# Renaming the semaphore-counter class and its factory method on the memory helper, across all three phases of the decoder-layer kernel

A Trainium2 kernel in raw Bass, reviewed for correctness before it was run.

## The reference

~~~python
import numpy as np
import jax
import jax.numpy as jnp
def _softmax(x, axis=-1):
    return jax.nn.softmax(x, axis=axis)
def _gelu(x):
    return jax.nn.gelu(x, approximate=True)
def _silu(x):
    return jax.nn.silu(x)
def _sigmoid(x):
    return jax.nn.sigmoid(x)
def _layernorm(x, axis=-1, eps=1e-05):
    m = jnp.mean(x, axis=axis, keepdims=True)
    v = jnp.var(x, axis=axis, keepdims=True)
    return (x - m) / jnp.sqrt(v + eps)
def _scatter_add(tgt, idx, src, axis=0):
    return tgt.at[idx].add(src)
def _segment_sum(src, seg, n):
    return jax.ops.segment_sum(src, seg, n)
kernel_name = 'mk_decoder_preln_d1_seqx_r2_47ac77'
def setup_inputs(seed: int=0):
    np.random.seed(seed)
    _w = jnp.asarray
    def _rec_inputs():
        import jax
        import jax.numpy as jnp
        _rk = jax.random.key(seed)
        x = -0.0002928 + 1 * jax.random.normal(jax.random.fold_in(_rk, 1), (16, 224, 512), jnp.float32)
        _lenS = 224 - jax.random.randint(jax.random.fold_in(_rk, 7), (16,), 0, max(1, 224 // 4) + 1, jnp.int32)
        _lenS2 = 750 - jax.random.randint(jax.random.fold_in(_rk, 8), (16,), 0, max(1, 750 // 4) + 1, jnp.int32)
        _ctx_1024P = jax.random.normal(jax.random.fold_in(_rk, 11), (16, 16, 512), jnp.float32)
        _ctx_1024c = jax.random.dirichlet(jax.random.fold_in(_rk, 511), 0.3 * jnp.ones((16,), jnp.float32), (16, 750))
        _ctx_1024t = jnp.einsum('bsk,bkd->bsd', _ctx_1024c, _ctx_1024P)
        _ctx_1024t = _ctx_1024t * jax.lax.rsqrt(jnp.mean(jnp.square(_ctx_1024t)) + 1e-12) * 0.953939
        ctx_1024 = 0.000376506 + 0.999991 * (_ctx_1024t + 0.3 * jax.random.normal(jax.random.fold_in(_rk, 611), (16, 750, 512), jnp.float32))
        _validS = jnp.arange(224)[None, :] < _lenS[:, None]
        _validS2 = jnp.arange(750)[None, :] < _lenS2[:, None]
        _causal = jnp.tril(jnp.ones((224, 224), dtype=bool))
        mask_1x1xSxS2_fk1 = jnp.where(jnp.broadcast_to(_validS2[0:1, None, None, :], (1, 1, 224, 750)), 1.0, 0.0).astype(jnp.float32)
        return (x, ctx_1024, mask_1x1xSxS2_fk1)
    x, ctx_1024, mask_1x1xSxS2_fk1 = _rec_inputs()
    def _L0_attn_setup():
        import jax, jax.numpy as jnp
        import numpy as np
        D_MODEL, D_INNER, D_STATE, D_CONV, DT_RANK = (512, 1024, 16, 4, 64)
        EPS = 1e-05
        def _rmsnorm(x, w):
            x = x.astype(jnp.float32)
            return x * jax.lax.rsqrt(jnp.mean(x * x, axis=-1, keepdims=True) + EPS) * w
        def _mamba_block(residual, norm_w, W_in, conv_w, conv_b, W_x, W_dt, b_dt, A_log, D, W_out):
            B, L, _ = residual.shape
            hidden = _rmsnorm(residual, norm_w)
            residual = residual.astype(jnp.float32)
            xz = hidden @ W_in
            x, z = jnp.split(xz, 2, axis=-1)
            xc = jax.lax.conv_general_dilated(x.transpose(0, 2, 1), conv_w[:, None, :], (1,), [(D_CONV - 1, 0)], dimension_numbers=('NCH', 'OIH', 'NCH'), feature_group_count=D_INNER)
            x = jax.nn.silu((xc + conv_b[None, :, None]).transpose(0, 2, 1))
            x_dbl = x @ W_x
            dt = jax.nn.softplus(x_dbl[..., :DT_RANK] @ W_dt + b_dt)
            Bm = x_dbl[..., DT_RANK:DT_RANK + D_STATE]
            Cm = x_dbl[..., DT_RANK + D_STATE:]
            A = -jnp.exp(A_log)
            def step(h, inp):
                x_t, dt_t, B_t, C_t = inp
                dA = jnp.exp(dt_t[..., None] * A)
                h = dA * h + (dt_t * x_t)[..., None] * B_t[:, None, :]
                y = jnp.einsum('bdn,bn->bd', h, C_t)
                return (h, y)
            h0 = jnp.zeros((B, D_INNER, D_STATE), jnp.float32)
            xs = (x.transpose(1, 0, 2), dt.transpose(1, 0, 2), Bm.transpose(1, 0, 2), Cm.transpose(1, 0, 2))
            _, ys = jax.lax.scan(step, h0, xs)
            y = ys.transpose(1, 0, 2) + x * D
            y = y * jax.nn.silu(z)
            out = y @ W_out
            return residual + out
        key = jax.random.key(seed)
        ks = jax.random.split(key, 10)
        s = 0.02
        residual = jax.random.normal(ks[0], (2, 1024, D_MODEL), dtype=jnp.float32)
        norm_w = jnp.ones((D_MODEL,), jnp.float32)
        W_in = jax.random.normal(ks[1], (D_MODEL, 2 * D_INNER), jnp.float32) * s
        conv_w = jax.random.normal(ks[2], (D_INNER, D_CONV), jnp.float32) * s
        conv_b = jnp.zeros((D_INNER,), jnp.float32)
        W_x = jax.random.normal(ks[3], (D_INNER, DT_RANK + 2 * D_STATE), jnp.float32) * s
        W_dt = jax.random.normal(ks[4], (DT_RANK, D_INNER), jnp.float32) * s
        b_dt = jax.random.uniform(ks[5], (D_INNER,), jnp.float32, -4.0, -2.0)
        A_log = jnp.log(jnp.broadcast_to(jnp.arange(1, D_STATE + 1, dtype=jnp.float32), (D_INNER, D_STATE)))
        D = jnp.ones((D_INNER,), jnp.float32)
        W_out = jax.random.normal(ks[6], (D_INNER, D_MODEL), jnp.float32) * s
        return dict(residual=residual, norm_w=norm_w, W_in=W_in, conv_w=conv_w, conv_b=conv_b, W_x=W_x, W_dt=W_dt, b_dt=b_dt, A_log=A_log, D=D, W_out=W_out)
    _L0_attn_all = _L0_attn_setup()
    _L0_attn_in = {k: v for k, v in _L0_attn_all.items() if k in ('norm_w', 'W_in', 'conv_w', 'conv_b', 'W_x', 'W_dt', 'b_dt', 'A_log', 'D', 'W_out')}
    del _L0_attn_all
    def _L0_xattn_setup():
        import jax, jax.numpy as jnp
        import numpy as np
        D_MODEL = 512
        NUM_HEADS = 16
        DEPTH = D_MODEL // NUM_HEADS
        NEG_INF_SCALE = -1000000000.0
        def _split_heads(x):
            B, S, _ = x.shape
            return x.reshape(B, S, NUM_HEADS, DEPTH).transpose(0, 2, 1, 3)
        key = jax.random.key(seed)
        ks = jax.random.split(key, 12)
        B, S = (2, 1024)
        q = jax.random.normal(ks[0], (B, S, D_MODEL), dtype=jnp.float32)
        k = jax.random.normal(ks[1], (B, S, D_MODEL), dtype=jnp.float32)
        v = jax.random.normal(ks[2], (B, S, D_MODEL), dtype=jnp.float32)
        mask = jnp.triu(jnp.ones((S, S), dtype=jnp.float32), k=1)[None, None]
        scale = 1.0 / np.sqrt(D_MODEL)
        Wq = jax.random.normal(ks[3], (D_MODEL, D_MODEL), dtype=jnp.float32) * scale
        bq = jnp.zeros((D_MODEL,), dtype=jnp.float32)
        Wk = jax.random.normal(ks[4], (D_MODEL, D_MODEL), dtype=jnp.float32) * scale
        bk = jnp.zeros((D_MODEL,), dtype=jnp.float32)
        Wv = jax.random.normal(ks[5], (D_MODEL, D_MODEL), dtype=jnp.float32) * scale
        bv = jnp.zeros((D_MODEL,), dtype=jnp.float32)
        Wo = jax.random.normal(ks[6], (D_MODEL, D_MODEL), dtype=jnp.float32) * scale
        bo = jnp.zeros((D_MODEL,), dtype=jnp.float32)
        return {'v': v, 'k': k, 'q': q, 'mask': mask, 'Wq': Wq, 'bq': bq, 'Wk': Wk, 'bk': bk, 'Wv': Wv, 'bv': bv, 'Wo': Wo, 'bo': bo}
    _L0_xattn_all = _L0_xattn_setup()
    _L0_xattn_in = {k: v for k, v in _L0_xattn_all.items() if k in ('Wq', 'bq', 'Wk', 'bk', 'Wv', 'bv', 'Wo', 'bo')}
    del _L0_xattn_all
    def _L0_ffn_setup():
        import jax, jax.numpy as jnp
        import numpy as np
        def _binarize(w):
            alpha = jax.lax.stop_gradient(jnp.mean(jnp.abs(w), axis=1, keepdims=True))
            bw = alpha * jnp.sign(w)
            return w + jax.lax.stop_gradient(bw - w)
        key = jax.random.key(seed)
        k1, k2, k3, k4, k5 = jax.random.split(key, 5)
        D, H = (512, 2048)
        x = jax.random.normal(k1, (64, 196, D), dtype=jnp.float32)
        w1 = jax.random.normal(k2, (H, D), dtype=jnp.float32) * 0.02
        b1 = jax.random.normal(k3, (H,), dtype=jnp.float32) * 0.02
        w2 = jax.random.normal(k4, (D, H), dtype=jnp.float32) * 0.02
        b2 = jax.random.normal(k5, (D,), dtype=jnp.float32) * 0.02
        return {'x': x, 'w1': w1, 'b1': b1, 'w2': w2, 'b2': b2}
    _L0_ffn_all = _L0_ffn_setup()
    _L0_ffn_in = {k: v for k, v in _L0_ffn_all.items() if k in ('w1', 'b1', 'w2', 'b2')}
    del _L0_ffn_all
    return {'x': x, 'ctx_1024': ctx_1024, 'mask_1x1xSxS2_fk1': mask_1x1xSxS2_fk1, 'L0_attn_norm_w': _L0_attn_in['norm_w'], 'L0_attn_W_in': _L0_attn_in['W_in'], 'L0_attn_conv_w': _L0_attn_in['conv_w'], 'L0_attn_conv_b': _L0_attn_in['conv_b'], 'L0_attn_W_x': _L0_attn_in['W_x'], 'L0_attn_W_dt': _L0_attn_in['W_dt'], 'L0_attn_b_dt': _L0_attn_in['b_dt'], 'L0_attn_A_log': _L0_attn_in['A_log'], 'L0_attn_D': _L0_attn_in['D'], 'L0_attn_W_out': _L0_attn_in['W_out'], 'L0_xattn_Wq': _L0_xattn_in['Wq'], 'L0_xattn_bq': _L0_xattn_in['bq'], 'L0_xattn_Wk': _L0_xattn_in['Wk'], 'L0_xattn_bk': _L0_xattn_in['bk'], 'L0_xattn_Wv': _L0_xattn_in['Wv'], 'L0_xattn_bv': _L0_xattn_in['bv'], 'L0_xattn_Wo': _L0_xattn_in['Wo'], 'L0_xattn_bo': _L0_xattn_in['bo'], 'L0_ffn_w1': _L0_ffn_in['w1'], 'L0_ffn_b1': _L0_ffn_in['b1'], 'L0_ffn_w2': _L0_ffn_in['w2'], 'L0_ffn_b2': _L0_ffn_in['b2']}
def reference(x, ctx_1024, mask_1x1xSxS2_fk1, L0_attn_norm_w, L0_attn_W_in, L0_attn_conv_w, L0_attn_conv_b, L0_attn_W_x, L0_attn_W_dt, L0_attn_b_dt, L0_attn_A_log, L0_attn_D, L0_attn_W_out, L0_xattn_Wq, L0_xattn_bq, L0_xattn_Wk, L0_xattn_bk, L0_xattn_Wv, L0_xattn_bv, L0_xattn_Wo, L0_xattn_bo, L0_ffn_w1, L0_ffn_b1, L0_ffn_w2, L0_ffn_b2):
    import jax
    import jax.numpy as jnp
    def _L0_attn_ref(residual, norm_w, W_in, conv_w, conv_b, W_x, W_dt, b_dt, A_log, D, W_out):
        import jax, jax.numpy as jnp
        import numpy as np
        D_MODEL, D_INNER, D_STATE, D_CONV, DT_RANK = (512, 1024, 16, 4, 64)
        EPS = 1e-05
        def _rmsnorm(x, w):
            x = x.astype(jnp.float32)
            return x * jax.lax.rsqrt(jnp.mean(x * x, axis=-1, keepdims=True) + EPS) * w
        def _mamba_block(residual, norm_w, W_in, conv_w, conv_b, W_x, W_dt, b_dt, A_log, D, W_out):
            B, L, _ = residual.shape
            hidden = _rmsnorm(residual, norm_w)
            residual = residual.astype(jnp.float32)
            xz = hidden @ W_in
            x, z = jnp.split(xz, 2, axis=-1)
            xc = jax.lax.conv_general_dilated(x.transpose(0, 2, 1), conv_w[:, None, :], (1,), [(D_CONV - 1, 0)], dimension_numbers=('NCH', 'OIH', 'NCH'), feature_group_count=D_INNER)
            x = jax.nn.silu((xc + conv_b[None, :, None]).transpose(0, 2, 1))
            x_dbl = x @ W_x
            dt = jax.nn.softplus(x_dbl[..., :DT_RANK] @ W_dt + b_dt)
            Bm = x_dbl[..., DT_RANK:DT_RANK + D_STATE]
            Cm = x_dbl[..., DT_RANK + D_STATE:]
            A = -jnp.exp(A_log)
            def step(h, inp):
                x_t, dt_t, B_t, C_t = inp
                dA = jnp.exp(dt_t[..., None] * A)
                h = dA * h + (dt_t * x_t)[..., None] * B_t[:, None, :]
                y = jnp.einsum('bdn,bn->bd', h, C_t)
                return (h, y)
            h0 = jnp.zeros((B, D_INNER, D_STATE), jnp.float32)
            xs = (x.transpose(1, 0, 2), dt.transpose(1, 0, 2), Bm.transpose(1, 0, 2), Cm.transpose(1, 0, 2))
            _, ys = jax.lax.scan(step, h0, xs)
            y = ys.transpose(1, 0, 2) + x * D
            y = y * jax.nn.silu(z)
            out = y @ W_out
            return residual + out
        return _mamba_block(residual, norm_w, W_in, conv_w, conv_b, W_x, W_dt, b_dt, A_log, D, W_out)
    def _L0_xattn_ref(v, k, q, mask, Wq, bq, Wk, bk, Wv, bv, Wo, bo):
        import jax, jax.numpy as jnp
        import numpy as np
        D_MODEL = 512
        NUM_HEADS = 16
        DEPTH = D_MODEL // NUM_HEADS
        NEG_INF_SCALE = -1000000000.0
        def _split_heads(x):
            B, S, _ = x.shape
            return x.reshape(B, S, NUM_HEADS, DEPTH).transpose(0, 2, 1, 3)
        B, Sq, _ = q.shape
        qh = _split_heads(q @ Wq + bq)
        kh = _split_heads(k @ Wk + bk)
        vh = _split_heads(v @ Wv + bv)
        logits = jnp.einsum('bhqd,bhkd->bhqk', qh, kh) / jnp.sqrt(jnp.asarray(DEPTH, dtype=jnp.float32))
        logits = logits + mask * NEG_INF_SCALE
        attn = jax.nn.softmax(logits, axis=-1)
        out = jnp.einsum('bhqk,bhkd->bhqd', attn, vh)
        out = out.transpose(0, 2, 1, 3).reshape(B, Sq, D_MODEL)
        return out @ Wo + bo
    def _L0_ffn_ref(x, w1, b1, w2, b2):
        import jax, jax.numpy as jnp
        import numpy as np
        def _binarize(w):
            alpha = jax.lax.stop_gradient(jnp.mean(jnp.abs(w), axis=1, keepdims=True))
            bw = alpha * jnp.sign(w)
            return w + jax.lax.stop_gradient(bw - w)
        bw1 = _binarize(w1)
        h = jnp.einsum('bsd,hd->bsh', x, bw1) + b1
        h = jax.nn.gelu(h, approximate=False)
        bw2 = _binarize(w2)
        out = jnp.einsum('bsh,dh->bsd', h, bw2) + b2
        return out
    x = x + _L0_attn_ref(_layernorm(x, axis=-1), L0_attn_norm_w, L0_attn_W_in, L0_attn_conv_w, L0_attn_conv_b, L0_attn_W_x, L0_attn_W_dt, L0_attn_b_dt, L0_attn_A_log, L0_attn_D, L0_attn_W_out)
    x = x + _L0_xattn_ref(ctx_1024, ctx_1024, _layernorm(x, axis=-1), mask_1x1xSxS2_fk1, L0_xattn_Wq, L0_xattn_bq, L0_xattn_Wk, L0_xattn_bk, L0_xattn_Wv, L0_xattn_bv, L0_xattn_Wo, L0_xattn_bo)
    x = x + _L0_ffn_ref(_layernorm(x, axis=-1), L0_ffn_w1, L0_ffn_b1, L0_ffn_w2, L0_ffn_b2)
    return x
_drawn_inputs = setup_inputs
def setup_inputs(seed=0):
    import zlib
    import numpy as np
    out = dict(_drawn_inputs(seed))
    spreads = {'L0_attn_norm_w': (1.0, 0.6),
     'L0_attn_conv_b': (0.0, 0.8),
     'L0_attn_D': (1.0, 0.6),
     'L0_xattn_bq': (0.0, 2.0),
     'L0_xattn_bk': (0.0, 2.0),
     'L0_xattn_bv': (0.0, 2.0),
     'L0_xattn_bo': (0.0, 2.0)}
    factors = {'L0_attn_W_in': 8.0,
     'L0_attn_conv_w': 8.0,
     'L0_attn_W_x': 8.0,
     'L0_attn_W_dt': 8.0,
     'L0_attn_b_dt': 8.0,
     'L0_attn_A_log': 8.0,
     'L0_attn_W_out': 8.0,
     'L0_ffn_b1': 200.0,
     'L0_ffn_b2': 200.0,
     'ctx_1024': 8.0,
     'L0_xattn_Wq': 8.0,
     'L0_xattn_Wk': 8.0,
     'L0_xattn_Wv': 8.0,
     'L0_xattn_Wo': 8.0,
     'L0_ffn_w1': 64.0,
     'L0_ffn_w2': 58.293}
    for name, (base, spread) in spreads.items():
        noise = np.random.default_rng([zlib.crc32(name.encode()), seed]).standard_normal(out[name].shape)
        drawn = base * np.exp(spread * noise) if base else spread * noise
        out[name] = jnp.asarray(drawn.astype(out[name].dtype))
    for name, factor in factors.items():
        out[name] = (out[name] * factor).astype(out[name].dtype)
    return out
~~~

## The kernel before

This version passed the check below.

Parts that the change does not touch are left out, as marked.

~~~python
from contextlib import ExitStack
import numpy as np
import concourse.bass as bass
from concourse import mybir
P = 128
F32 = mybir.dt.float32
F32R = mybir.dt.float32r
ALU = mybir.AluOpType
ACT = mybir.ActivationFunctionType
AX_X = mybir.AxisListType.X
BANK = 512
EPS = 1e-5
NEG_INF_SCALE = -1e9
LOG1P_SMALL = 2.0 ** -8
class Signal:
    def __init__(self, sem):
        self.sem, self.value = sem, 0
    def after(self, instruction, by=1):
        instruction.then_inc(self.sem, by)
        self.value += by
        return self.sem, self.value
def wait(engine, *events):
    for event in events:
        if event is not None:
            engine.wait_ge(*event)
class Memory:
    def __init__(self, nc, stack, prefix):
        self.nc, self.stack, self.prefix = nc, stack, prefix
    def sbuf(self, name, shape, dtype=F32):
        return self.stack.enter_context(self.nc.sbuf_tensor(self.prefix + name, shape, dtype))
    def psum(self, name, shape):
        return self.stack.enter_context(self.nc.psum_tensor(self.prefix + name, shape, F32))
    def signal(self, name):
        return Signal(self.stack.enter_context(self.nc.semaphore(self.prefix + name)))
def newton_rsqrt(dve, done, out, guess, value, tmp):
    wait(dve, done.after(dve.tensor_tensor(tmp, guess, guess, ALU.mult)))
    wait(dve, done.after(dve.tensor_tensor(tmp, tmp, value, ALU.mult)))
    wait(dve, done.after(dve.tensor_scalar(tmp, tmp, -0.5, 1.5, ALU.mult, ALU.add)))
    event = done.after(dve.tensor_tensor(out, tmp, guess, ALU.mult))
    wait(dve, event)
    return event
def mamba_phase(nc, t, x1_dram, bc_dram, mv1, wsum):
    B, L, D = t["x"].shape
    TT = L // 2
    KD = D // P
    DI = t["W_out"].shape[0]
    M = DI // P
    R = t["W_dt"].shape[0]
    N = t["A_log"].shape[1]
    Q = N // 4
    TAPS = t["conv_w"].shape[1]
    PAIRS = M // 2
    SLOTS = 4 * PAIRS
    assert TT <= P and 2 * L <= BANK and R + 2 * N <= P
    pe, act, dve, pool, sp = nc.tensor, nc.scalar, nc.vector, nc.gpsimd, nc.sync
    with ExitStack() as stack:
        mem = Memory(nc, stack, "a_")
        w_in = mem.sbuf("w_in", [P, KD, 2 * DI])
        w_out = mem.sbuf("w_out", [P, M, D])
        w_x = mem.sbuf("w_x", [P, M, R + 2 * N])
        w_dt = mem.sbuf("w_dt", [R, DI])
        a_neg = mem.sbuf("a_neg", [P, M, N])
        norm_w = mem.sbuf("norm_w", [P, KD])
        conv_w = mem.sbuf("conv_w", [P, M, TAPS])
        conv_b = mem.sbuf("conv_b", [P, M])
        b_dt = mem.sbuf("b_dt", [P, M])
        d_skip = mem.sbuf("d_skip", [P, M])
        ident = mem.sbuf("ident", [P, P])
        series_bias = mem.sbuf("series_bias", [P, 1])
        xt = [mem.sbuf(f"xt{i}", [TT, 2, D]) for i in range(3)]
        ln = mem.sbuf("ln", [TT, 2, D])
        stats = mem.sbuf("stats", [TT, 2, 6])
        mv = mem.sbuf("mv", [TT, 2, 2])
        var_eps = mem.sbuf("var_eps", [TT, 2])
        guess = mem.sbuf("guess", [TT, 2])
        logv = mem.sbuf("logv", [TT, 2])
        ntmp = mem.sbuf("ntmp", [TT, 2])
        rstd = mem.sbuf("rstd", [TT, 2])
        ssum = mem.sbuf("ssum", [TT, 2])
        stats1 = mem.sbuf("stats1", [TT, 2, 6])
        hT = mem.sbuf("hT", [P, KD, L])
        square = hT[0:TT].rearrange("p k l -> p (k l)")[:, 0:D]
        conv = mem.sbuf("conv", [P, M, L])
        soft = mem.sbuf("soft", [P, M, L])
        xs = [mem.sbuf(f"xs{i}", [P, M, L]) for i in range(2)]
        zs = [mem.sbuf(f"zs{i}", [P, M, L]) for i in range(2)]
        dt = [mem.sbuf(f"dt{i}", [P, M, L]) for i in range(2)]
        yT = [mem.sbuf(f"yT{i}", [P, M, L]) for i in range(2)]
        piece = [mem.sbuf(f"piece{i}", [P, D]) for i in range(2)]
        xd = mem.sbuf("xd", [R + 2 * N, L])
        bmat = [mem.sbuf(f"bmat{i}", [P, Q, L]) for i in range(2)]
        cmat = [mem.sbuf(f"cmat{i}", [P, Q, L]) for i in range(2)]
        dA = [mem.sbuf(f"dA{i}", [P, 2, Q, L]) for i in range(2)]
        hs = [mem.sbuf(f"hs{i}", [P, 2, Q, L]) for i in range(3)]
        wide = mem.psum("wide", [P, 4, BANK])
        narrow = mem.psum("narrow", [P, 2, BANK])
        yps = mem.psum("yps", [P, 2, BANK])
        S = {n: mem.signal(n) for n in (
            "w", "xin0", "xin1", "xin2", "xout0", "xout1", "xout2", "piece0", "piece1", "bcst", "bc0", "bc1",
            "const", "dve", "act", "pool", "hT_ps", "wide_ps", "xd_ps", "y_ps", "o_ps",
            "dA", "dbx", "u", "scan", "hc", "evac", "xs_done", "zs_done")}
        k_in = t["W_in"].rearrange("(k p) m -> p k m", p=P)
        for k in range(KD):
            S["w"].after(sp.dma_start(w_in[:, k, :], k_in[:, k, :]), 16)
        for dst, src in (
            (w_out[:], t["W_out"].rearrange("(m p) d -> p m d", p=P)),
            (w_x[:], t["W_x"].rearrange("(m p) r -> p m r", p=P)),
            (w_dt[:], t["W_dt"]),
            (a_neg[:], t["A_log"].rearrange("(m p) n -> p m n", p=P)),
            (norm_w[:], t["norm_w"]), (conv_w[:], t["conv_w"].rearrange("(m p) k -> p m k", p=P)),
            (conv_b[:], t["conv_b"]), (b_dt[:], t["b_dt"]), (d_skip[:], t["D"]), (ident[:], t["ident"]),
        ):
            weights = S["w"].after(act.dma_start(dst, src), 16)
        act.preload_act_table_set("natural_log_exp_and_others")
        wait(act, weights)
        e = S["act"].after(act.activation(a_neg[:], a_neg[:], ACT.Exp))
        wait(dve, e)
        S["const"].after(dve.tensor_scalar(a_neg[:], a_neg[:], -1.0, None, ALU.mult))
        S["const"].after(dve.memset(series_bias[:], -(3.0 ** 0.5) / 4.0))
        for i in range(2):
            consts = S["const"].after(dve.memset(dA[i][:, :, :, 0:1], 0.0))
        for engine in (pe, act, dve, pool):
            wait(engine, weights, consts)
        ev = {}
        def got(*key):
            assert key in ev or min(key[1:]) < 0, key
            return ev.get(key)
        def load_x(b):
            wait(sp, got("x1_stored", b - 3))
            ev["x", b] = S[f"xin{b % 3}"].after(
                sp.dma_start(xt[b % 3][:], t["x"][b].rearrange("(i p) d -> p i d", p=TT)), 16)
        def row_stats(b):
            wait(dve, got("x", b))
            for i in range(2):
                e = S["dve"].after(dve.bn_stats(stats[:, i, :], xt[b % 3][:, i, :]))
            wait(dve, e)
            for i in range(2):
                e = S["dve"].after(dve.bn_aggr(mv[:, i, :], stats[:, i, :]))
            wait(dve, e)
            ev["var", b] = S["dve"].after(dve.tensor_scalar(var_eps[:], mv[:, :, 1], EPS, None, ALU.add))
        def guess_rsqrt(b, what, src, scale):
            wait(act, got(what, b))
            e = S["act"].after(act.activation(logv[:], src, ACT.Ln, scale=scale))
            wait(act, e)
            ev["guess_" + what, b] = S["act"].after(act.activation(guess[:], logv[:], ACT.Exp, scale=-0.5))
        def normalise(b):
            wait(dve, got("guess_var", b))
            newton_rsqrt(dve, S["dve"], rstd[:], guess[:], var_eps[:], ntmp[:])
            wait(dve, got("hT_read", b - 1))
            for i in range(2):
                ev["ln", b] = S["dve"].after(dve.tensor_scalar(
                    ln[:, i, :], xt[b % 3][:, i, :], mv[:, i, 0:1], rstd[:, i:i + 1], ALU.subtract, ALU.mult))
        def mean_square(b):
            wait(act, got("ln", b), got("z_ps_all", b - 1))
            for i in range(2):
                e = S["act"].after(act.activation(square, ln[:, i, :], ACT.Square, accum_out=ssum[:, i:i + 1]))
                wait(act, e)
            ev["sumsq", b] = e
            wait(pool, got("ln", b))
            ev["res", b] = S["pool"].after(pool.tensor_tensor(xt[b % 3][:], xt[b % 3][:], ln[:], ALU.add))
        def mean_square_eps(b):
            wait(dve, got("sumsq", b))
            ev["ms", b] = S["dve"].after(dve.tensor_scalar(var_eps[:], ssum[:], 1.0 / D, EPS, ALU.mult, ALU.add))
        def rms(b):
            wait(dve, got("guess_ms", b))
            newton_rsqrt(dve, S["dve"], rstd[:], guess[:], var_eps[:], ntmp[:])
            wait(dve, got("res", b))
            for i in range(2):
                ev["rms", b] = S["dve"].after(dve.tensor_scalar(
                    ln[:, i, :], ln[:, i, :], rstd[:, i:i + 1], None, ALU.mult))
        def transpose_h(b):
            wait(pe, got("rms", b), got("x1", b - 3), got("xd", b - 1))
            for k in range(KD):
                for i in range(2):
                    col = (k % 2) * L + i * TT
                    e = S["hT_ps"].after(pe.transpose(
                        narrow[:, k // 2, col:col + TT], ln[:, i, k * P:(k + 1) * P], ident[0:TT, 0:TT]))
            ev["hT_ps", b] = ev["hT_read", b] = e
        def scale_hT(b):
            wait(act, got("hT_ps", b), got("z_ps_all", b - 1))
            for k in range(KD):
                ev["hT", b] = S["act"].after(act.activation(
                    hT[:, k, :], narrow[:, k // 2, (k % 2) * L:(k % 2 + 1) * L], ACT.Copy, scale=norm_w[:, k:k + 1]))
        def project(b, first, pairs, free, name):
            wait(pe, got("hT", b), *free)
            for pair in pairs:
                for j in range(2):
                    m = first + 2 * pair + j
                    for k in range(KD):
                        mm = pe.matmul(wide[:, pair, j * L:(j + 1) * L], w_in[:, k, m * P:(m + 1) * P],
# ... lines 191 to 367 left out
            (-7, softplus_abs), (-6, softplus_exp), (-5, softplus_min), (-4, softplus_series),
            (-3, softplus_difference), (-2, softplus_sum), (-1, skip),
            *((q * PAIRS - PAIRS + 1, lambda b, q=q: spread_bc(b, q)) for q in range(1, 4)),
            (SLOTS + 1, gate), (SLOTS + 2, out_proj), (SLOTS + 3, add_residual),
        ]
        for slot in range(-25, B * SLOTS + 4):
            for b in range(B):
                at = slot - b * SLOTS
                if 1 <= at <= SLOTS:
                    sum_states(b * SLOTS + at - 1)
                if 0 <= at < SLOTS:
                    chunk(b, at)
                if 1 <= at <= SLOTS:
                    add_y(b, at - 1)
            for b in range(B):
                for offset, step in steps:
                    if slot - b * SLOTS == offset:
                        step(b)
            if slot >= 0:
                every = B * SLOTS // len(pieces)
                n = slot // every
                if n < len(pieces) and slot % every == 0:
                    load_piece(n)
                if n < len(pieces) and slot % every == every - 1:
                    sum_piece(n)
        for b in range(B - 3, B):
            wait(sp, ev["x1_stored", b])
        nc.all_engine_barrier()
def rstd_of_rows(nc, mem, mv, rstd, done_act, done_dve):
    rows, tiles, _ = mv.shape
    var_eps, guess, tmp = (mem.sbuf(n, [rows, tiles]) for n in ("row_var", "row_guess", "row_tmp"))
    e = done_dve.after(nc.vector.tensor_scalar(var_eps[:], mv[:, :, 1], EPS, None, ALU.add))
    wait(nc.scalar, e)
    wait(nc.scalar, done_act.after(nc.scalar.activation(guess[:], var_eps[:], ACT.Ln)))
    e = done_act.after(nc.scalar.activation(guess[:], guess[:], ACT.Exp, scale=-0.5))
    wait(nc.vector, e)
    return newton_rsqrt(nc.vector, done_dve, rstd[:], guess[:], var_eps[:], tmp[:])
def attention_phase(nc, t, x1_dram, x2_dram, mv1, mv2):
    B, D, KEYS = t["ctxT"].shape
    L = x1_dram.shape[1]
    TT = L // 2
    KD = D // P
    HEADS = 16
    DH = D // HEADS
    GROUP = P // DH
    GROUPS = HEADS // GROUP
    SLOTS = HEADS
    KC = 125
    CHUNKS = KEYS // KC
    HALF = KEYS // 2
    HPAD = HALF + HALF % 2
    KPAD = 2 * HPAD
    RING = GROUP + 1
    SCALE = float(DH) ** -0.5
    assert KC * CHUNKS == KEYS and CHUNKS % 2 == 0 and 2 * L <= BANK and HPAD <= BANK
    pe, act, dve, pool, sp = nc.tensor, nc.scalar, nc.vector, nc.gpsimd, nc.sync
    with ExitStack() as stack:
        mem = Memory(nc, stack, "b_")
        wk = [mem.sbuf(f"wk_{n}", [P, KD, D], F32R) for n in ("hi", "lo")]
        wv = [mem.sbuf(f"wv_{n}", [P, KD, D], F32R) for n in ("hi", "lo")]
        wq = mem.sbuf("wq", [P, KD, D])
        wo = mem.sbuf("wo", [P, KD, D])
        bq = mem.sbuf("bq", [P, KD])
        bk = mem.sbuf("bk", [P, KD])
        bv = mem.sbuf("bv", [P, D])
        bo = mem.sbuf("bo", [P, D])
        ident = mem.sbuf("ident", [P, P])
        mask = mem.sbuf("mask", [TT, 2, KEYS])
        rstd = mem.sbuf("rstd", [TT, 2 * B])
        raw = [mem.sbuf(f"raw{i}", [P, KPAD]) for i in range(2)]
        ctx = [mem.sbuf(f"ctx_{n}", [P, KD, KPAD], F32R) for n in ("hi", "lo")]
        k32 = mem.sbuf("k32", [P, HPAD])
        kT = [[mem.sbuf(f"kT{i}_{n}", [P, KPAD], F32R) for n in ("hi", "lo")] for i in range(2)]
        v = [mem.sbuf(f"v{i}", [KC, CHUNKS, D]) for i in range(2)]
        xt = [mem.sbuf(f"xt{i}", [TT, 2, D]) for i in range(2)]
        ln = mem.sbuf("ln", [TT, 2, D])
        stats = mem.sbuf("stats", [TT, 2, 6])
        hT = mem.sbuf("hT", [P, KD, L])
        q32 = mem.sbuf("q32", [P, L])
        qz = [[mem.sbuf(f"qz{i}_{n}", [P, GROUP, L], F32R) for n in ("hi", "lo")] for i in range(2)]
        sc = [mem.sbuf(f"sc{i}", [TT, 2, KEYS]) for i in range(2)]
        nmax = mem.sbuf("nmax", [TT, 2, HEADS])
        esum = mem.sbuf("esum", [TT, 2, HEADS])
        rsum = mem.sbuf("rsum", [TT, 2, GROUP])
        rwide = mem.sbuf("rwide", [TT, 2, GROUP, DH])
        pT = [mem.sbuf(f"pT{i}", [KC, CHUNKS, L]) for i in range(RING)]
        rb = mem.sbuf("rb", [P, L])
        oT = mem.sbuf("oT", [P, GROUPS, L])
        sps = mem.psum("sps", [P, 4, BANK])
        tps = mem.psum("tps", [P, 2, BANK])
        vps = mem.psum("vps", [P, BANK])
        ups = mem.psum("ups", [P, BANK])
        S = {n: mem.signal(n) for n in (
            "w", "raw0", "raw1", "xin0", "xin1", "xout0", "xout1", "const", "act", "dve", "pool",
            "unit", "s_ps", "ttr", "exp", "t_ps", "pt_act", "pt_dve", "pv", "ctx_hi", "ctx_lo", "k_hi", "k_lo",
            "q_hi", "q_lo", "free_act", "free_dve")}
        ev = {}
        def got(*key):
            assert key in ev or min(key[1:]) < 0, key
            return ev.get(key)
        for dst, src in (
            (wq[:], t["Wq"].rearrange("(k p) n -> p k n", p=P)), (wo[:], t["Wo"].rearrange("(k p) n -> p k n", p=P)),
            (bq[:], t["bq"]), (bk[:], t["bk"]), (ident[:], t["ident"]),
            (bv[:], t["bv"].partition_broadcast(P)), (bo[:], t["bo"].partition_broadcast(P)),
            (mask[:], t["mask"].rearrange("(i p) k -> p i k", p=TT)),
        ):
            weights = S["w"].after(act.dma_start(dst, src), 16)
        wait(dve, weights)
        S["const"].after(dve.tensor_scalar(bq[:], bq[:], SCALE, None, ALU.mult))
        S["const"].after(dve.tensor_scalar(mask[:], mask[:], NEG_INF_SCALE, None, ALU.mult))
        for i in range(2):
            for part in qz[i]:
                S["const"].after(dve.memset(part[:].bitcast(F32), 0.0))
            consts = S["const"].after(dve.memset(raw[i][:], 0.0))
        for engine in (pe, act, dve, pool, sp):
            wait(engine, weights, consts)
        rstd_ready = rstd_of_rows(nc, mem, mv1, rstd, S["act"], S["dve"])
        n = 0
        for w, name in ((wk, "Wk"), (wv, "Wv")):
            src = t[name].rearrange("(k p) n -> p k n", p=P)
            for k in range(KD):
                stage = raw[n % 2]
                wait(sp, got("raw_used", n - 2))
                e = S[f"raw{n % 2}"].after(sp.dma_start(stage[:, 0:D], src[:, k, :]), 16)
                wait(dve, e)
                e = S["ctx_hi"].after(dve.tensor_copy(w[0][:, k, :], stage[:, 0:D]))
                wait(pool, e)
                ev["raw_used", n] = S["ctx_lo"].after(
                    pool.tensor_tensor(w[1][:, k, :], stage[:, 0:D], w[0][:, k, :].bitcast(F32), ALU.subtract))
                n += 1
        split_weights = ev["raw_used", n - 1]
        wait(pe, split_weights)
        wait(dve, split_weights)
        for i in range(2):
            consts = S["const"].after(dve.memset(raw[i][:], 0.0))
        wait(sp, consts)
        TERMS = ((0, 0), (0, 1), (1, 0))
        def load_x1(b):
            wait(sp, got("x2_stored", b - 2))
            ev["x1", b] = S[f"xin{b % 2}"].after(
                sp.dma_start(xt[b % 2][:], x1_dram[b].rearrange("(i p) d -> p i d", p=TT)), 16)
        def normalise(b):
            wait(dve, got("x1", b), got("hT_ps", b - 1, 1), rstd_ready)
            for i in range(2):
                ev["ln", b] = S["dve"].after(dve.tensor_scalar(
                    ln[:, i, :], xt[b % 2][:, i, :], mv1[:, 2 * b + i, 0:1], rstd[:, 2 * b + i:2 * b + i + 1],
                    ALU.subtract, ALU.mult))
            wait(pool, ev["ln", b])
            for i in range(2):
                ev["res", b] = S["pool"].after(pool.tensor_tensor(xt[b % 2][:, i, :], xt[b % 2][:, i, :], bo[0:TT, :], ALU.add))
        last_free = [None]
        def unit_begins():
            wait(pe, last_free[0])
        def transpose_h(b, part):
            unit_begins()
            wait(pe, got("ln", b))
            for k2 in range(2):
                for i in range(2):
                    mm = pe.transpose(ups[:, k2 * L + i * TT:k2 * L + (i + 1) * TT],
                                      ln[:, i, (2 * part + k2) * P:(2 * part + k2 + 1) * P], ident[0:TT, 0:TT])
            ev["hT_ps", b, part] = S["unit"].after(mm)
            wait(act, ev["hT_ps", b, part], got("q_ps", b - 1, GROUPS - 1))
            ev["hT", b] = last_free[0] = S["free_act"].after(act.activation(
                hT[:, 2 * part:2 * part + 2, :], ups[:, 0:2 * L].rearrange("p (k l) -> p k l", k=2), ACT.Copy))
        def load_ctx(b):
            for k in range(KD):
                n = b * KD + k
                wait(sp, got("ctx_lo", n - 2))
                ev["raw", n] = S[f"raw{n % 2}"].after(
                    sp.dma_start(raw[n % 2][:, 0:KEYS], t["ctxT"][b].rearrange("(k p) s -> p k s", p=P)[:, k, :]), 16)
                wait(dve, ev["raw", n], got("k_ps", b - 1, GROUPS - 1, 1))
                ev["ctx_hi", n] = S["ctx_hi"].after(dve.tensor_copy(ctx[0][:, k, :], raw[n % 2][:]))
                wait(pool, ev["ctx_hi", n], got("k_ps", b - 1, GROUPS - 1, 1))
                ev["ctx_lo", n] = ev["ctx", b] = S["ctx_lo"].after(pool.tensor_tensor(
                    ctx[1][:, k, :], raw[n % 2][:], ctx[0][:, k, :].bitcast(F32), ALU.subtract))
        def project_k(b, g, half):
            G = b * GROUPS + g
            unit_begins()
            wait(pe, got("ctx", b))
            cols = slice(half * HPAD, (half + 1) * HPAD)
            for n, (i, j) in enumerate(TERMS):
                for k in range(KD):
                    mm = pe.matmul(ups[:, 0:HPAD], wk[i][:, k, g * P:(g + 1) * P], ctx[j][:, k, cols],
                                   start=(n == 0 and k == 0), stop=(n == 2 and k == KD - 1))
            ev["k_ps", b, g, half] = S["unit"].after(mm)
# ... lines 553 to 572 left out
        def project_q(b, g):
            G = b * GROUPS + g
# ... lines 575 to 615 left out
        def transpose_p(n):
            wait(pe, got("exp", n))
            for pair in range(CHUNKS // 2):
# ... lines 619 to 628 left out
                G = (n - RING) // GROUP
# ... lines 630 to 638 left out
        def weigh_v(b, g):
            G = b * GROUPS + g
# ... lines 641 to 652 left out
                                   pT[n % RING][:, c, :], start=(c == 0), stop=(c == CHUNKS - 1))
            ev["pv", b, g] = S["pv"].after(mm)
            unit_begins()
            wait(pe, e)
            for i in range(2):
                mm = pe.matmul(ups[:, i * TT:(i + 1) * TT], rwide[:, i].rearrange("p j d -> p (j d)"),
                               ident[0:TT, 0:TT], start=True, stop=True)
            ev["r_ps", G] = S["unit"].after(mm)
            wait(act, ev["r_ps", G], got("oT", G - 1))
            ev["rb", G] = last_free[0] = S["free_act"].after(act.activation(rb[:], ups[:, 0:L], ACT.Copy))
        def scale_o(b, g):
            G = b * GROUPS + g
            wait(dve, got("pv", b, g), got("rb", G), got("o_ps", b - 1))
            ev["oT", G] = S["dve"].after(dve.tensor_tensor(oT[:, g, :], vps[:, 0:L], rb[:], ALU.mult))
        def out_proj(b, i):
            unit_begins()
            wait(pe, got("oT", b * GROUPS + GROUPS - 1))
            for g in range(GROUPS):
                mm = pe.matmul(ups[0:TT, :], oT[:, g, i * TT:(i + 1) * TT], wo[:, g, :],
                               start=(g == 0), stop=(g == GROUPS - 1))
            ev["o_ps", b] = S["unit"].after(mm)
            wait(dve, ev["o_ps", b], got("res", b))
            e = last_free[0] = S["free_dve"].after(
                dve.tensor_tensor(xt[b % 2][:, i, :], xt[b % 2][:, i, :], ups[0:TT, :], ALU.add))
            wait(dve, e)
            e = S["dve"].after(dve.bn_stats(stats[:, i, :], xt[b % 2][:, i, :]))
            wait(dve, e)
            e = S["dve"].after(dve.bn_aggr(mv2[:, 2 * b + i, :], stats[:, i, :]))
            if i == 1:
                wait(sp, e)
                ev["x2_stored", b] = S[f"xout{b % 2}"].after(
                    sp.dma_start(x2_dram[b].rearrange("(i p) d -> p i d", p=TT), xt[b % 2][:]), 16)
        steps = [
            (-9, load_x1), (-7, normalise), (-6, load_ctx),
            (-5, lambda b: transpose_h(b, 0)), (-4, lambda b: transpose_h(b, 1)),
            *((4 * g - 4 + half, lambda b, g=g, half=half: project_k(b, g, half))
              for g in range(GROUPS) for half in range(2)),
            *((4 * g - 2, lambda b, g=g: project_q(b, g)) for g in range(GROUPS)),
            (-3, lambda b: project_v(b, 0)), (-2, lambda b: project_v(b, 1)), (-2, lambda b: project_v(b, 2)),
            (-1, lambda b: project_v(b, 3)), (-1, lambda b: project_v(b, 4)), (0, lambda b: project_v(b, 5)),
            *((4 * g + 5, lambda b, g=g: weigh_v(b, g)) for g in range(GROUPS)),
            *((4 * g + 6, lambda b, g=g: scale_o(b, g)) for g in range(GROUPS)),
            (SLOTS + 3, lambda b: out_proj(b, 0)), (SLOTS + 4, lambda b: out_proj(b, 1)),
        ]
        for slot in range(-9, B * SLOTS + 5):
            if 0 <= slot < B * SLOTS:
                scores(slot)
                softmax(slot)
            for b in range(B):
                for offset, step in steps:
                    if slot - b * SLOTS == offset:
                        step(b)
            if 1 <= slot <= B * SLOTS:
                transpose_p(slot - 1)
        for b in range(B - 2, B):
            wait(sp, ev["x2_stored", b])
        nc.all_engine_barrier()
def ffn_phase(nc, t, x2_dram, out, mv2, wsum):
    B, L, D = x2_dram.shape
    TT = L // 2
    TILES = 4
    T = TILES * TT
    STEPS = B * L // T
    KD = D // P
    F = t["w1"].shape[0]
    FT = F // P
    LAG = 2
    assert T <= BANK and D <= BANK and wsum.shape[1] == FT + F // D * KD
    pe, act, dve, pool, sp = nc.tensor, nc.scalar, nc.vector, nc.gpsimd, nc.sync
    with ExitStack() as stack:
        mem = Memory(nc, stack, "c_")
        s1 = mem.sbuf("s1", [P, KD, F], F32R)
        s2 = mem.sbuf("s2", [P, FT, D], F32R)
        raw = [mem.sbuf(f"raw{i}", [P, F]) for i in range(2)]
        b1 = mem.sbuf("b1", [P, FT])
        b2 = mem.sbuf("b2", [P, D])
        ident = mem.sbuf("ident", [P, P])
        ones = mem.sbuf("ones", [P, P])
        alpha1 = mem.sbuf("alpha1", [P, FT])
        alpha2 = mem.sbuf("alpha2", [P, KD])
        diag = mem.sbuf("diag", [P, KD, P])
        alpha2_row = mem.sbuf("alpha2_row", [P, D])
        rstd = mem.sbuf("rstd", [TT, 2 * B])
        xt = [mem.sbuf(f"xt{i}", [TT, TILES, D]) for i in range(3)]
        ln = mem.sbuf("ln", [TT, TILES, D])
        hT = [[mem.sbuf(f"hT{i}_{n}", [P, KD, T], F32R) for n in ("hi", "lo")] for i in range(2)]
        g32 = [mem.sbuf(f"g32_{i}", [P, T]) for i in range(2)]
        gT = [[mem.sbuf(f"gT{i}_{n}", [P, T], F32R) for n in ("hi", "lo")] for i in range(LAG + 1)]
        prod = [mem.sbuf(f"prod{i}", [TT, D]) for i in range(2)]
        tps = mem.psum("tps", [P, BANK])
        fps = mem.psum("fps", [P, 3, BANK])
        ops = mem.psum("ops", [P, TILES, BANK])
        S = {n: mem.signal(n) for n in (
            "w", "raw0", "raw1", "xin0", "xin1", "xin2", "xout0", "xout1", "xout2", "const", "act", "dve",
            "sign1", "sign2", "pool", "t_ps", "h_hi", "h_lo", "f_ps", "gelu", "g_hi", "g_lo", "o_ps", "prod", "sum")}
        ev = {}
        def got(*key):
            assert key in ev or min(key[1:]) < 0, key
            return ev.get(key)
        for dst, src in ((b1[:], t["b1"]), (ident[:], t["ident"]), (b2[:], t["b2"].partition_broadcast(P))):
            weights = S["w"].after(act.dma_start(dst, src), 16)
        rstd_ready = rstd_of_rows(nc, mem, mv2, rstd, S["act"], S["dve"])
        w1T = t["w1T"].rearrange("(k p) f -> p k f", p=P)
        w2T = t["w2T"].rearrange("(a c p) d -> a p c d", p=P, c=F // D)
        loads = [(w1T[:, k, :], s1[:, k, :], "sign1") for k in range(KD)]
        loads += [(w2T[a], s2[:, a * (F // D):(a + 1) * (F // D), :], "sign2") for a in range(KD)]
        for n, (src, dst, name) in enumerate(loads):
            stage = raw[n % 2][:] if name == "sign1" else raw[n % 2][:].rearrange("p (c d) -> p c d", d=D)
            wait(sp, got("sign", n - 2))
            e = S[f"raw{n % 2}"].after(sp.dma_start(stage, src), 16)
            wait(act, e)
            ev["sign", n] = S[name].after(act.activation(dst, stage, ACT.Sign))
        signs1, signs2 = ev["sign", KD - 1], ev["sign", 2 * KD - 1]
        for engine in (dve, pe, act, pool):
            wait(engine, weights)
        alpha1_ready = S["const"].after(dve.tensor_scalar(alpha1[:], wsum[:, 0:FT], 1.0 / D, None, ALU.mult))
        e = S["const"].after(dve.tensor_reduce(
            alpha2[:], wsum[:, FT:].rearrange("p (r c) -> p r c", c=F // D), AX_X, ALU.add))
        wait(dve, e)
        for k in range(KD):
            S["const"].after(dve.tensor_scalar(diag[:, k, :], ident[:], alpha2[:, k:k + 1], 1.0 / F, ALU.mult, ALU.mult))
        e = S["const"].after(dve.memset(ones[:], 1.0))
        wait(pe, e)
        for k in range(KD):
            mm = pe.matmul(tps[:, k * P:(k + 1) * P], ones[:], diag[:, k, :], start=True, stop=True)
        e = S["t_ps"].after(mm)
        wait(dve, e)
        alpha2_ready = S["const"].after(dve.tensor_copy(alpha2_row[:], tps[:, 0:D]))
        wait(pe, alpha2_ready)
        wait(act, alpha1_ready)
        x2_tiles = x2_dram.rearrange("b (i p) d -> p (b i) d", p=TT)
        out_tiles = out.rearrange("b (i p) d -> p (b i) d", p=TT)
        def load_x2(c):
            wait(sp, got("stored", c - 3))
            ev["x2", c] = S[f"xin{c % 3}"].after(
                sp.dma_start(xt[c % 3][:], x2_tiles[:, TILES * c:TILES * (c + 1), :]), 16)
        def normalise(c):
            wait(dve, got("x2", c), got("h_ps", c - 1, KD - 1), rstd_ready)
            for i in range(TILES):
                n = TILES * c + i
                ev["ln", c] = S["dve"].after(dve.tensor_scalar(
                    ln[:, i, :], xt[c % 3][:, i, :], mv2[:, n, 0:1], rstd[:, n:n + 1], ALU.subtract, ALU.mult))
            wait(pool, ev["ln", c])
            for i in range(TILES):
                ev["res", c] = S["pool"].after(pool.tensor_tensor(
                    xt[c % 3][:, i, :], xt[c % 3][:, i, :], b2[0:TT, :], ALU.add))
        def transpose_h(c, k):
            wait(pe, got("ln", c), got("h_lo", c, k - 1) if k else got("h_lo", c - 1, KD - 1))
            for i in range(TILES):
                mm = pe.transpose(tps[:, i * TT:(i + 1) * TT], ln[:, i, k * P:(k + 1) * P], ident[0:TT, 0:TT])
            ev["h_ps", c, k] = S["t_ps"].after(mm)
            hi, lo = hT[c % 2]
            used = got("f_ps", (c - 2) * FT + FT - 1)
            wait(act, ev["h_ps", c, k], used)
            e = S["h_hi"].after(act.activation(hi[:, k, :], tps[:, 0:T], ACT.Copy))
            wait(dve, e, used)
            ev["h_lo", c, k] = S["h_lo"].after(
                dve.tensor_tensor(lo[:, k, :], tps[:, 0:T], hi[:, k, :].bitcast(F32), ALU.subtract))
        def hidden(n):
            c, f = n // FT, n % FT
            wait(pe, got("h_lo", c, KD - 1), signs1, got("gelu", n - 3))
            for k in range(KD):
                for part in range(2):
                    mm = pe.matmul(fps[:, n % 3, 0:T], s1[:, k, f * P:(f + 1) * P], hT[c % 2][part][:, k, :],
                                   start=(k == 0 and part == 0), stop=(k == KD - 1 and part == 1))
            ev["f_ps", n] = S["f_ps"].after(mm)
            wait(act, ev["f_ps", n], got("g_lo", n - 2))
            ev["gelu", n] = S["gelu"].after(act.activation(
                g32[n % 2][:], fps[:, n % 3, 0:T], ACT.Gelu, scale=alpha1[:, f:f + 1], bias=b1[:, f:f + 1]))
            hi, lo = gT[n % (LAG + 1)]
            wait(dve, ev["gelu", n], got("o_ps", n - LAG - 1))
            e = S["g_hi"].after(dve.tensor_copy(hi[:], g32[n % 2][:]))
            wait(pool, e, got("o_ps", n - LAG - 1))
            ev["g_lo", n] = S["g_lo"].after(pool.tensor_tensor(lo[:], g32[n % 2][:], hi[:].bitcast(F32), ALU.subtract))
        def second(n):
            c, f = n // FT, n % FT
            wait(pe, got("g_lo", n), signs2)
            for i in range(TILES):
                if f == 0:
                    wait(pe, got("prod", c - 1, i))
                for part in range(2):
                    mm = pe.matmul(ops[0:TT, i, :], gT[n % (LAG + 1)][part][:, i * TT:(i + 1) * TT], s2[:, f, :],
                                   start=(f == 0 and part == 0), stop=(f == FT - 1 and part == 1))
                if f == FT - 1:
                    ev["o_tile", c, i] = S["o_ps"].after(mm)
# ... lines 838 to 863 left out
def decoder_layer(nc, t, out):
    B, L, D = t["x"].shape
    TT = L // 2
    N = t["A_log"].shape[1]
    F = t["w1"].shape[0]
    x1_dram = nc.dram_tensor("x1_scratch", (B, L, D), F32).ap()
    x2_dram = nc.dram_tensor("x2_scratch", (B, L, D), F32).ap()
    bc_dram = nc.dram_tensor("bc_scratch", (B, 2 * N, L), F32).ap()
    with ExitStack() as stack:
        mem = Memory(nc, stack, "")
        mv1 = mem.sbuf("mv1", [TT, 2 * B, 2])
        mv2 = mem.sbuf("mv2", [TT, 2 * B, 2])
# ... lines 876 to 879 left out
def kernel(**inputs):
    import concourse.bacc as bacc
    from concourse.bass_utils import run_bass_kernel_spmd
    def columns(a):
        return np.asarray(a).reshape(-1, P).T
    i = {k: np.asarray(v) for k, v in inputs.items()}
    mamba = {k: i["L0_attn_" + k] for k in ("W_in", "conv_w", "W_x", "W_dt", "A_log", "W_out")}
# ... lines 887 to 895 left out
    t = {k: nc.dram_tensor(k + "_dram", a.shape, mybir.dt.from_np(a.dtype), kind="ExternalInput").ap()
         for k, a in arrays.items()}
    out = nc.dram_tensor("out_dram", i["x"].shape, F32, kind="ExternalOutput").ap()
    decoder_layer(nc, t, out)
    result = run_bass_kernel_spmd(nc, [{k + "_dram": a for k, a in arrays.items()}], core_ids=[0])
    return result.results[0]["out_dram"]
~~~

## The change

The class that pairs a hardware semaphore with its running count is renamed from `Signal` to `Counted`, and the factory on `Memory` from `signal` to `semaphore`, so that the helper's methods are named after what they allocate. The Mamba, attention and feed-forward phases build their `S` dictionaries through the new name. The instruction stream, semaphore names, counts and buffers are meant to stay exactly as they were.

~~~diff
--- before.py
+++ after.py
@@ -11,9 +11,9 @@
 BANK = 512
 EPS = 1e-5
 NEG_INF_SCALE = -1e9
 LOG1P_SMALL = 2.0 ** -8
-class Signal:
+class Counted:
     def __init__(self, sem):
         self.sem, self.value = sem, 0
     def after(self, instruction, by=1):
         instruction.then_inc(self.sem, by)
@@ -29,10 +29,10 @@
     def sbuf(self, name, shape, dtype=F32):
         return self.stack.enter_context(self.nc.sbuf_tensor(self.prefix + name, shape, dtype))
     def psum(self, name, shape):
         return self.stack.enter_context(self.nc.psum_tensor(self.prefix + name, shape, F32))
-    def signal(self, name):
-        return Signal(self.stack.enter_context(self.nc.semaphore(self.prefix + name)))
+    def semaphore(self, name):
+        return Counted(self.stack.enter_context(self.nc.semaphore(self.prefix + name)))
 def newton_rsqrt(dve, done, out, guess, value, tmp):
     wait(dve, done.after(dve.tensor_tensor(tmp, guess, guess, ALU.mult)))
     wait(dve, done.after(dve.tensor_tensor(tmp, tmp, value, ALU.mult)))
     wait(dve, done.after(dve.tensor_scalar(tmp, tmp, -0.5, 1.5, ALU.mult, ALU.add)))
@@ -94,9 +94,9 @@
         hs = [mem.sbuf(f"hs{i}", [P, 2, Q, L]) for i in range(3)]
         wide = mem.psum("wide", [P, 4, BANK])
         narrow = mem.psum("narrow", [P, 2, BANK])
         yps = mem.psum("yps", [P, 2, BANK])
-        S = {n: mem.signal(n) for n in (
+        S = {n: mem.semaphore(n) for n in (
             "w", "xin0", "xin1", "xin2", "xout0", "xout1", "xout2", "piece0", "piece1", "bcst", "bc0", "bc1",
             "const", "dve", "act", "pool", "hT_ps", "wide_ps", "xd_ps", "y_ps", "o_ps",
             "dA", "dbx", "u", "scan", "hc", "evac", "xs_done", "zs_done")}
         k_in = t["W_in"].rearrange("(k p) m -> p k m", p=P)
@@ -456,9 +456,9 @@
         sps = mem.psum("sps", [P, 4, BANK])
         tps = mem.psum("tps", [P, 2, BANK])
         vps = mem.psum("vps", [P, BANK])
         ups = mem.psum("ups", [P, BANK])
-        S = {n: mem.signal(n) for n in (
+        S = {n: mem.semaphore(n) for n in (
             "w", "raw0", "raw1", "xin0", "xin1", "xout0", "xout1", "const", "act", "dve", "pool",
             "unit", "s_ps", "ttr", "exp", "t_ps", "pt_act", "pt_dve", "pv", "ctx_hi", "ctx_lo", "k_hi", "k_lo",
             "q_hi", "q_lo", "free_act", "free_dve")}
         ev = {}
@@ -741,9 +741,9 @@
         prod = [mem.sbuf(f"prod{i}", [TT, D]) for i in range(2)]
         tps = mem.psum("tps", [P, BANK])
         fps = mem.psum("fps", [P, 3, BANK])
         ops = mem.psum("ops", [P, TILES, BANK])
-        S = {n: mem.signal(n) for n in (
+        S = {n: mem.semaphore(n) for n in (
             "w", "raw0", "raw1", "xin0", "xin1", "xin2", "xout0", "xout1", "xout2", "const", "act", "dve",
             "sign1", "sign2", "pool", "t_ps", "h_hi", "h_lo", "f_ps", "gelu", "g_hi", "g_lo", "o_ps", "prod", "sum")}
         ev = {}
         def got(*key):
~~~

## The check

The check is the build for the chip, then a run in the instruction-level simulator with its race detector on. The run must end, and the outputs must be finite and agree with the reference within bounds. The ways it can end:

A. it passes
B. a data race: two accesses to the same memory (SBUF, PSUM or DRAM) that nothing orders, a PSUM bank conflict among them
C. a semaphore race: a wait that different increments can meet, or an increment or clear that is not ordered with a wait and can change what the wait sees
D. deadlock or hang: instructions wait on each other for ever, whether the build finds the cycle, the simulator stops, or the run times out
E. NaN or inf turns up in an output or on the way
F. wrong values: finite, but they differ from the reference by more than the check allows
G. a read of memory that was never written or still holds another tile's data, or an access out of bounds
H. the build refuses the kernel: no space, an operand or instruction that the hardware rules do not allow, or a check of the builder such as low-precision accumulation
I. the chip stops the program with an error

## The review, before the run

The earlier version passed this check. The question is therefore whether any edited line changes the emitted program, or whether a stale name stops the build.

**The class.** Only the header changes, from `class Signal:` to `class Counted:`. The constructor still sets `self.sem, self.value = sem, 0`. `after` still calls `instruction.then_inc(self.sem, by)`, adds `by` and returns `(sem, value)`. Events remain plain tuples, so `engine.wait_ge(*event)` receives the same arguments. No visible line tests the class by name.

**The factory.** `def semaphore(self, name)` returns `Counted(self.stack.enter_context(self.nc.semaphore(self.prefix + name)))`. The inner call is on `self.nc`, not on `self`, so the new method does not call itself. `Memory` has the attributes `nc`, `stack` and `prefix` and the methods `sbuf` and `psum`, so the new name hides nothing. The semaphore still enters the same `ExitStack`, so its lifetime is unchanged.

**Call sites.** Three phases build `S`, and all three now read `S = {n: mem.semaphore(n) for n in (`. The tuples of names are unchanged context. `rstd_of_rows` takes a `mem` but calls only `mem.sbuf`; its counters arrive as `done_act` and `done_dve`. `newton_rsqrt` uses only `done.after`. `decoder_layer` makes a `Memory` with an empty prefix, and its visible calls are `mem.sbuf`.

**Least trusted place.** The omitted lines deserve the least trust, because a leftover `mem.signal(...)` there would raise an AttributeError while the kernel is built.
- Lines 876 to 879 are four lines, which is what the `wsum` allocation and the three phase calls need.
- The gaps in the three phases lie inside step functions and loops, after each phase has built its complete `S`. The visible code around them uses only `S[...]`, `ev` and `got`.
- A semaphore created there would break the style of the whole file.

**Semaphore budget.** The tuples hold 29 names in the Mamba phase, 27 in attention and 25 in the feed-forward phase. The total of 81 is below the 256 per core even if none were released between phases. The prefixes `a_`, `b_` and `c_` keep the names distinct.

**Counts.**
- Mamba's `w` receives 4 SP and 10 ACT DMAs at 16 each, and the last event waits for 224, the full sum.
- Attention's `w` receives 8 DMAs, so the wait is for 128.
- The feed-forward `w` receives 3 DMAs, so the wait is for 48.
- Double- and triple-buffered loads keep one semaphore per slot, as in `S[f"raw{n % 2}"]` and `S[f"xin{c % 3}"]`. Two loads in flight for different slots cannot fill each other's count.

**Ordering of buffers.** Every wait line is untouched. For example, `wait(sp, got("x1_stored", b - 3))` still guards `xt[b % 3]`, and `wait(pe, last_free[0])` still guards `ups`. `got("h_lo", c, k - 1)` still guards `tps` in the feed-forward phase. No reuse distance moves.

**PSUM.** The phases hold 4+2+2, 4+2+1+1 and 1+3+4 banks, which is eight each time. No allocation line changes.

**Initialisation, shapes and numerics.** The memsets of `dA`, `qz` and the padding of `raw`, the F32R splits, the activation functions and the loop bounds are all outside the diff. Instruction order is the same, so the simulator should see the same accesses and the race detector the same edges.

**Deadlock.** The values waited for come from the same calls to `after` in the same order, so no wait gains or loses an increment.

Chances: A 97%, B 0.3%, C 0.3%, D 0.3%, E 0.1%, F 0.3%, G 0.2%, H 1.4%, I 0.1%.

Forecast: A

## The result

The version passed the check.

## Why

The edit replaces six lines: one class header, the two lines of the factory method, and three call sites. All of them are Python run while the kernel is built. The version before passed the check, so what has to hold is that these lines build the same program. The pass agrees with that.

**The class.** `class Counted:` keeps the constructor `self.sem, self.value = sem, 0`. In `after` it keeps `instruction.then_inc(self.sem, by)`, the sum, and the returned `self.sem, self.value`. `wait` unpacks that tuple in `engine.wait_ge(*event)`, and nothing visible asks for the class by name. Had the class header alone been renamed, the factory would have raised a NameError at the first semaphore.

**The factory.** The method now has the same name as the builder call inside it. It is safe because the inner call goes through the other object: `self.nc.semaphore(self.prefix + name)`. With `self.semaphore(...)` there, the method would have called itself until Python stopped it, and nothing would have been built. `Memory.__init__` sets only `nc`, `stack` and `prefix`, so no attribute of an instance hides the new method.

**The call sites.** All three phases read `S = {n: mem.semaphore(n) for n in (`. One left as `mem.signal(n)` would have raised an AttributeError when its phase was built. The build completed, so no such call remains on any path that ran, the left-out lines included.

**One counter per semaphore.** This property gives each printed wait its number. The comprehension makes each object once, and later uses look it up in `S`.
- In the Mamba phase `S["w"]` is raised by 4 SP loads and 10 ACT loads, 16 each. The last event therefore waits for 224, which is the whole sum.
- In attention 8 loads give 128, and in the feed-forward phase 3 loads give 48.
- Had the rename turned `S["w"]` into a fresh `Counted` over the same semaphore at each use, the last event would have asked for 16. Early loads could have met that while others were still in flight (not run).

**Slot semaphores.** `S[f"raw{n % 2}"]` in the feed-forward phase stays paired with `wait(sp, got("sign", n - 2))`. The earlier load on that semaphore has been awaited by ACT before the next one is issued. The names in the tuples are unchanged context, so no two slots were merged.

**Resources.** The three tuples hold 29, 27 and 25 names, 81 in all. The Trainium skill, in its top page "Trainium Kernel Development and Optimization", gives 256 semaphores per NeuronCore. PSUM allocations stay at eight banks per phase.

**What is not settled.** A pass does not show that the two versions emit identical instructions; no listing of either program is printed. The left-out lines are known only through the pass and the statement that the change does not touch them. How much room the outputs had inside the bounds is not shown either.

## On a chip

No chip run is shown for either version. The Trainium skill's page "ScalarE: Activation LUTs" says that activation results are not fp32-exact, with `Exp` measured up to 165 ULP off. Whether the simulator follows the chip's tables for the `Exp`, `Ln` and `Gelu` used here is not shown, and by the code the rename leaves that question as it was.

## The review in hindsight

The review was right, at 97% for A. The deciding step was to treat the earlier pass as the base and ask only whether an edited line changes the emitted program or leaves a stale name. It then closed the one trap peculiar to this rename: "The inner call is on `self.nc`, not on `self`, so the new method does not call itself."

It put the least trust in the left-out lines, which was the proper place, since a leftover `mem.signal` or `Signal` there could still have stopped the build. Its argument that such a call "would break the style of the whole file" is a likelihood and not a proof. The listing says that only parts the change does not touch were left out, so a semaphore made there through the factory would still have used the old name. A search of the full file for `.signal(` and `Signal` would decide it, but the full file is not printed.

The counts of 224, 128 and 48, the 81 semaphores and the eight banks per phase all agree with the printed code.

## What to carry to other kernels

When a helper class or factory is renamed in code that builds a kernel, check that the body is the same, that every caller follows, and that a method named like the builder call it wraps still calls the builder object and not itself. Check too that each semaphore still has exactly one counting object, because the wait values are taken from its running sum. Search the code outside the diff for the old names as well, and compare the names, the order of creation and the wait values with those of the earlier version; a rename also carries over any fault that version had.
